# A change to a kernel

A Trainium2 kernel in Tile for eight cores. Each change is traced through the code before it is run; then its result is given, and at the end why.

## The kernel

This version passes the check below. Lines that stand in the diff are not repeated here, as marked.

~~~python
import concourse.bass as bass
import concourse.tile as tile
from concourse import mybir
BF = mybir.dt.bfloat16
F32 = mybir.dt.float32
ACTF = mybir.ActivationFunctionType
ALU = mybir.AluOpType
AX = mybir.AxisListType
NB = 2
S = 512
T = 4
D = 256
# ... lines 13 to 19 stand in the diff
    pass
def setup(tc, k, ins):
# ... lines 22 to 33 stand in the diff
        out=k.ident[:], in_=k.ident[:], compare_op=ALU.not_equal, fill=1.0,
        base=0, pattern=[[-1, 128]], channel_multiplier=1,
# ... lines 36 to 97 stand in the diff
    w1n = k.ov.tile([128, 18, D], BF, name="w1n", offset=38912)
    nc.sync.dma_start(out=w1n[:, 0:16, :], in_=ins["L0_ffn_W1"].rearrange("e i h -> i e h"))
# ... lines 100 to 111 stand in the diff
    wgn = k.stage.tile([16, D], BF, name="wgn")
    nc.sync.dma_start(out=wgn[:], in_=ins["L0_ffn_Wg"])
    ecb = c.tile([128, E], BF, name="ecb")
    nc.sync.dma_start(out=ecb[:], in_=ins["L0_ffn_bias_corr"].partition_broadcast(128))
    k.ecb = c.tile([128, E], F32, name="ecbf")
    nc.vector.tensor_copy(out=k.ecb[:], in_=ecb[:])
    k.wg = c.tile([128, 2, E], BF, name="wgT")
    ps = k.mm.tile([128, 1024], BF, name="mmps", tag="mm")
    for kk in range(2):
        nc.tensor.transpose(ps[:, kk * 16:(kk + 1) * 16], wgn[:, kk * 128:(kk + 1) * 128], k.ident[0:16, 0:16])
    nc.vector.tensor_copy(out=k.wg[:].rearrange("p k e -> p (k e)"), in_=ps[:, 0:32])
    k.w1 = c.tile([128, 18, 2, 128], BF, name="w1T")
    k.w2 = c.tile([128, 18, 2, 128], BF, name="w2T")
    n = 0
    order = [4, 0, 1, 2, 3]
    for g in order:
        e0, ne = g * 4, (4 if g < 4 else 2)
        for dst, src in ((k.w1, w1n), (k.w2, w2n)):
            ps = k.mm.tile([128, 8, 128], BF, name="mmps", tag="mm")
            for e in range(ne):
                for kk in range(2):
                    s = src[:, e0 + e, kk * 128:(kk + 1) * 128] if src is w1n else src[:, e0 + e, kk, :]
                    nc.tensor.transpose(ps[:, e * 2 + kk, :], s, k.ident[:])
            o = dst[:, e0:e0 + ne].rearrange("p e k i -> p (e k) i")
            if n % 2 == 0:
                nc.scalar.copy(out=o, in_=ps[:, 0:2 * ne])
# ... lines 138 to 143 stand in the diff
        out=k.lt[:], in_=k.lt[:], compare_op=ALU.is_gt, fill=0.0, base=0,
        pattern=[[1, 4], [-1, 4]], channel_multiplier=0,
    )
def setup_b(tc, k, ins):
    nc = tc.nc
    c = k.const
    wn = {}
    for nm in ("Wq", "Wk", "Wv", "Wg"):
        pool = k.stage if nm in ("Wq", "Wk") else c
# ... lines 153 to 170 stand in the diff
    wT = {}
    for nm in ("Wq", "Wk"):
        wT[nm] = k.stage.tile([128, 4, 2, 128], BF, name="T" + nm)
        ps = k.mm.tile([128, 8, 128], BF, name="mmps", tag="mm")
        for d in range(4):
            for kk in range(2):
                nc.tensor.transpose(ps[:, d * 2 + kk, :], wn[nm][:, kk, d * 128:(d + 1) * 128], k.ident[:])
        nc.scalar.copy(out=wT[nm][:].rearrange("p d k i -> p (d k) i"), in_=ps[:])
    k.M = c.tile([128, 2, D], BF, name="bM")
    for m in range(2):
        ps = k.mm.tile([128, 512], F32, name="mmps", tag="mm")
        for d in range(4):
            nc.tensor.matmul(
                ps[:, 0:D], lhsT=wT["Wq"][:, d, m, :], rhs=wT["Wk"][:, d].rearrange("p k i -> p (k i)"),
                start=d == 0, stop=d == 3,
# ... lines 186 to 205 stand in the diff
        out=k.cmask[:], in_=k.cmask[:], compare_op=ALU.is_ge, fill=-1e30, base=0,
        pattern=[[-1, 128]], channel_multiplier=1,
    )
def layernorm(tc, k, src, keep=False):
    nc = tc.nc
    st = k.small.tile([128, T, 6], F32, name="lnst")
    mv = k.small.tile([128, T, 2], F32, name="lnmv")
    for t in range(T):
        nc.vector.bn_stats(out=st[:, t, :], in_=src[:, t, :])
        nc.vector.bn_aggr(out=mv[:, t, :], in_=st[:, t, :])
    ve = k.small.tile([128, T], F32, name="lnve")
    nc.gpsimd.tensor_scalar(out=ve[:], in0=mv[:, :, 1], scalar1=EPS, scalar2=None, op0=ALU.add)
    rs = k.small.tile([128, T], F32, name="lnrs")
    nc.gpsimd.tensor_tensor(out=rs[:], in0=ve[:], in1=k.mhalf[:], op=ALU.pow)
    h = k.act.tile([128, T, D], BF, name="h")
    ps = k.mm.tile([128, 2, 512], BF, name="mmps", tag="mm")
    for t in range(T):
        nc.vector.tensor_scalar(
            out=h[:, t, :], in0=src[:, t, :], scalar1=mv[:, t, 0:1], scalar2=rs[:, t:t + 1],
            op0=ALU.subtract, op1=ALU.mult,
        )
        for kk in range(2):
            nc.tensor.transpose(ps[:, kk, t * 128:(t + 1) * 128], h[:, t, kk * 128:(kk + 1) * 128], k.ident[:])
    hT = k.act.tile([128, 2, 512], BF, name="hT")
    nc.scalar.copy(out=hT[:], in_=ps[:])
    return h, hT
def attn_a(tc, k, b):
    nc = tc.nc
    _, hT = layernorm(tc, k, k.xin[:, b])
    qT = k.act.tile([128, 4, 512], BF, name="qT", tag="a4b")
    kT = k.act.tile([128, 4, 512], BF, name="kT", tag="a4a")
    va = k.va[b]
    for t2 in range(2):
        ps = k.mm.tile([128, 2, D], F32, name="mmps", tag="mm")
        for t in range(2):
            for kk in range(2):
                tt = t2 * 2 + t
                nc.tensor.matmul(
                    ps[:, t, :], lhsT=hT[:, kk, tt * 128:(tt + 1) * 128], rhs=k.wv[:, kk, 512:768],
                    start=kk == 0, stop=kk == 1,
                )
        nc.vector.tensor_copy(
            out=va[:, 2 * t2:2 * t2 + 2, :, 0:16], in_=ps[:].rearrange("p t (h d) -> p t h d", d=16)
        )
    for hg in range(4):
        for dst, w, n in ((kT, k.wk, 4), (qT, k.wq, 0)):
            ps = k.mm.tile([128, 512], F32, name="mmps", tag="mm")
            for kk in range(2):
                nc.tensor.matmul(
                    ps[:], lhsT=w[:, kk, hg * 128:(hg + 1) * 128], rhs=hT[:, kk, :], start=kk == 0, stop=kk == 1
                )
            bias = k.qkb[:, n + hg:n + hg + 1]
            if n:
# ... lines 259 to 300 stand in the diff
                    nc.gpsimd.affine_select(
# ... lines 302 to 320 stand in the diff
        ps = k.mm.tile([128, 512], F32, name="mmps", tag="mm")
        for h in range(NH):
            hg, g = divmod(h, 4)
            if hg == 0:
# ... lines 325 to 333 stand in the diff
                    start=n == 0, stop=n == len(blocks) - 1,
                )
        pv = ps[:, 0:272].rearrange("p (h d) -> p h d", d=17)
        rl = k.small.tile([128, NH, 1], F32, name="rl")
        nc.vector.reciprocal(out=rl[:], in_=pv[:, :, 16:17])
        nc.vector.tensor_tensor(
            out=cx[:, i, :].rearrange("p (h d) -> p h d", d=16), in0=pv[:, :, 0:16],
            in1=rl[:].to_broadcast([128, NH, 16]), op=ALU.mult,
        )
        for kk in range(2):
            nc.tensor.transpose(cps[:, kk, i * 128:(i + 1) * 128], cx[:, i, kk * 128:(kk + 1) * 128], k.ident[:])
    cT = k.act.tile([128, 2, 512], BF, name="cT", tag="a2y")
    nc.scalar.copy(out=cT[:], in_=cps[:])
    x1 = k.resp.tile([128, T, D], F32, name="x1", tag="x", bufs=5)
    for t2 in range(2):
        ps = k.mm.tile([128, 2, D], F32, name="mmps", tag="mm")
        for t in range(2):
            tt = t2 * 2 + t
            for kk in range(2):
                nc.tensor.matmul(
                    ps[:, t, :], lhsT=cT[:, kk, tt * 128:(tt + 1) * 128], rhs=k.wout[:, kk, :],
                    start=kk == 0, stop=kk == 1,
                )
        nc.vector.tensor_tensor(
            out=x1[:, 2 * t2:2 * t2 + 2, :], in0=ps[:], in1=k.res[b][:, 2 * t2:2 * t2 + 2, :], op=ALU.add
        )
    return x1
def router(tc, k, hT):
    nc = tc.nc
    v = nc.vector
    sm = k.small
    ps = k.mm.tile([128, 512], F32, name="mmps", tag="mm")
    for t in range(T):
        for kk in range(2):
            nc.tensor.matmul(
                ps[:, t * E:(t + 1) * E], lhsT=hT[:, kk, t * 128:(t + 1) * 128], rhs=k.wg[:, kk, :],
                start=kk == 0, stop=kk == 1,
            )
    s = sm.tile([128, T, E], F32, name="rs")
    nc.scalar.activation(out=s[:].rearrange("p t e -> p (t e)"), in_=ps[:, 0:T * E], func=ACTF.Exp, scale=-1.0)
    v.tensor_scalar(out=s[:], in0=s[:], scalar1=1.0, scalar2=None, op0=ALU.add)
    v.reciprocal(out=s[:], in_=s[:])
    c = sm.tile([128, T, E], F32, name="rc")
    v.tensor_tensor(out=c[:], in0=s[:], in1=k.ecb[:].unsqueeze(1).to_broadcast([128, T, E]), op=ALU.add)
    c4 = c[:].rearrange("p t (g x) -> p (t g) x", x=4)
    hl = sm.tile([128, 2, T * 4, 2], F32, name="rhl")
    v.tensor_tensor(out=hl[:, 0], in0=c4[:, :, 0:2], in1=c4[:, :, 2:4], op=ALU.max)
    v.tensor_tensor(out=hl[:, 1], in0=c4[:, :, 0:2], in1=c4[:, :, 2:4], op=ALU.min)
    t1 = sm.tile([128, 3, T * 4], F32, name="rt1")
    v.tensor_tensor(out=t1[:, 0], in0=hl[:, 0, :, 0], in1=hl[:, 0, :, 1], op=ALU.min)
    v.tensor_tensor(out=t1[:, 1:3], in0=hl[:, :, :, 0], in1=hl[:, :, :, 1], op=ALU.max)
    v.tensor_tensor(out=t1[:, 0], in0=t1[:, 0], in1=t1[:, 2], op=ALU.max)
    gs = sm.tile([128, T, 4], F32, name="rgs")
    v.tensor_tensor(out=gs[:].rearrange("p t g -> p (t g)"), in0=t1[:, 0], in1=t1[:, 1], op=ALU.add)
    ga = gs[:].unsqueeze(3).to_broadcast([128, T, 4, 4])
    gb = gs[:].unsqueeze(2).to_broadcast([128, T, 4, 4])
    gt = sm.tile([128, T, 4, 4], F32, name="rgt")
    eq = sm.tile([128, T, 4, 4], F32, name="req")
    v.tensor_tensor(out=gt[:], in0=gb, in1=ga, op=ALU.is_gt)
    v.tensor_tensor(out=eq[:], in0=gb, in1=ga, op=ALU.is_equal)
    v.tensor_tensor(out=eq[:], in0=eq[:], in1=k.lt[:].unsqueeze(1).to_broadcast([128, T, 4, 4]), op=ALU.mult)
    v.tensor_tensor(out=gt[:], in0=gt[:], in1=eq[:], op=ALU.add)
    gm = sm.tile([128, T * 4], F32, name="rgm")
    v.tensor_reduce(out=gm[:], in_=gt[:].rearrange("p t a b -> p (t a) b"), axis=AX.X, op=ALU.add)
    v.tensor_scalar(out=gm[:], in0=gm[:], scalar1=1.5, scalar2=None, op0=ALU.is_lt)
    arr = sm.tile([128, T, 20], F32, name="rarr")
    v.memset(arr[:, :, 16:20], -3e38)
    v.tensor_tensor(
        out=arr[:, :, 0:16].rearrange("p t (g x) -> p t g x", x=4),
        in0=c[:].rearrange("p t (g x) -> p t g x", x=4),
        in1=gm[:].rearrange("p (t g) -> p t g", g=4).unsqueeze(3).to_broadcast([128, T, 4, 4]), op=ALU.mult,
    )
    m8 = sm.tile([128, T, 8], F32, name="rm8")
    for t in range(T):
        v.max(out=m8[:, t, :], in_=arr[:, t, 0:16])
    v.memset(m8[:, :, 4:8], -3e38)
    rp = sm.tile([128, T, 20], F32, name="rrp")
    for t in range(T):
        v.match_replace(out=rp[:, t, :], in_to_replace=m8[:, t, :], in_values=arr[:, t, :], imm_value=1e30)
    w = sm.tile([128, T, E], F32, name="rw")
    v.scalar_tensor_tensor(out=w[:], in0=rp[:, :, 0:16], scalar=1e29, in1=s[:], op0=ALU.is_ge, op1=ALU.mult)
    sw = sm.tile([128, T], F32, name="rsw")
# ... lines 416 to 430 stand in the diff
    for q in range(2):
        cwb = k.ov.tile([128, 8, 512], BF, name="cwb", tag="cwb", bufs=3, offset=38912)
        nc.sync.dma_start(
            out=cwb[:].rearrange("p e t -> p (e t)"),
            in_=dr[8 * q:8 * q + 8, :].rearrange("e t -> (e t)").partition_broadcast(128),
        )
        out.append(cwb)
    return out
def ffn(tc, k, x, out_dt=F32, post=None):
# ... lines 440 to 456 stand in the diff
        else:
            e0 = 2 * (ep % 4)
            nc.vector.tensor_tensor(out=hd[:], in0=r[:], in1=cwb[ep // 4][:, e0:e0 + 2, :], op=ALU.mult)
            nc.vector.tensor_tensor(out=hd[:], in0=hd[:], in1=r[:], op=ALU.mult)
# ... lines 461 to 467 stand in the diff
                )
# ... lines 469 to 475 stand in the diff
    h, hT = layernorm(tc, k, x[:])
    xb = k.resp.tile([128, T, D], F32, name="xb", tag="x", bufs=5)
    nc.gpsimd.tensor_tensor(out=xb[:], in0=x[:], in1=k.bo[:].unsqueeze(1).to_broadcast([128, T, D]), op=ALU.add)
    qp = k.act.tile([128, 2, 512], BF, name="qp", tag="a2x")
    for m in range(2):
        ps = k.mm.tile([128, 512], F32, name="mmps", tag="mm")
        for kk in range(2):
            nc.tensor.matmul(ps[:], lhsT=k.M[:, kk, m * 128:(m + 1) * 128], rhs=hT[:, kk, :], start=kk == 0, stop=kk == 1)
# ... lines 484 to 492 stand in the diff
                     start=True, stop=False, skip_group_check=True)
    for i in range(T):
        sl = slice(i * 128, (i + 1) * 128)
        for kk in range(2):
            nc.tensor.matmul(ps[:, i, :], lhsT=qp[:, kk, sl], rhs=hT[:, kk, sl], start=False, stop=kk == 1, skip_group_check=True)
    nm = k.small.tile([128, T], F32, name="bnm")
    nc.vector.tensor_reduce(out=nm[:], in_=ps[:], axis=AX.X, op=ALU.max)
    sc = 512 ** -0.5
    nc.vector.tensor_scalar(out=nm[:], in0=nm[:], scalar1=-sc, scalar2=None, op0=ALU.mult)
    pe = k.act.tile([128, T, 128], BF, name="bpe")
    sm = k.small.tile([128, T], F32, name="bsm")
    for i in range(T):
        nc.scalar.activation(out=pe[:, i, :], in_=ps[:, i, :], func=ACTF.Exp, bias=nm[:, i:i + 1], scale=sc, accum_out=sm[:, i:i + 1])
    nc.vector.reciprocal(out=sm[:], in_=sm[:])
    nc.vector.tensor_tensor(out=pe[:], in0=pe[:], in1=sm[:].unsqueeze(2).to_broadcast([128, T, 128]), op=ALU.mult)
    pt = k.mm.tile([128, 4, 128], BF, name="mmps", tag="mm")
    for i in range(T):
        nc.tensor.transpose(pt[:, i, :], pe[:, i, :], k.ident[:])
    for i in range(T):
        nc.vector.tensor_copy(out=at[:, i, i * 128:(i + 1) * 128], in_=pt[:, i, :])
    for pack in (((0, 0), (2, 384)), ((1, 0),)):
        ps = k.mm.tile([128, 512], F32, name="mmps", tag="mm")
        for n, (j, o) in enumerate(pack):
            w = 512 - 128 * (j + 1)
            q = slice(128 * (j + 1), 512)
# ... lines 518 to 524 stand in the diff
    g = k.act.tile([128, 2, 512], BF, name="bgT", tag="a2y")
    for m in range(2):
        ps = k.mm.tile([128, 512], F32, name="mmps", tag="mm")
# ... lines 528 to 540 stand in the diff
        ds = slice(d * 128, (d + 1) * 128)
        ps = k.mm.tile([128, 512], F32, name="mmps", tag="mm")
        for kk in range(2):
            nc.tensor.matmul(ps[:], lhsT=k.bwg[:, kk, ds], rhs=hT[:, kk, :], start=kk == 0, stop=kk == 1)
        nc.scalar.activation(out=th[:, d, :], in_=ps[:], func=ACTF.Tanh, bias=k.bg[:, d:d + 1], scale=0.5)
        ps = k.mm.tile([128, 512], F32, name="mmps", tag="mm")
        for kk in range(2):
            nc.tensor.matmul(ps[:], lhsT=k.bwv[:, kk, ds], rhs=g[:, kk, :], start=kk == 0, stop=False)
        nc.tensor.matmul(ps[:], lhsT=k.bv[:, ds], rhs=rsum[:], start=False, stop=True)
        nc.vector.scalar_tensor_tensor(out=oT[:, d, :], in0=th[:, d, :], scalar=1.0, in1=ps[:], op0=ALU.add, op1=ALU.mult)
    x3 = k.resp.tile([128, T, D], F32, name="x3", tag="x", bufs=5)
    for t2 in range(2):
        ps = k.mm.tile([128, 2, D], F32, name="mmps", tag="mm")
        for t in range(2):
            tt = 2 * t2 + t
            for d in range(4):
                nc.tensor.matmul(ps[:, t, :], lhsT=oT[:, d, tt * 128:(tt + 1) * 128], rhs=k.bwo[:, d, :], start=d == 0, stop=d == 3)
        sl = slice(2 * t2, 2 * t2 + 2)
        nc.vector.tensor_tensor(out=x3[:, sl, :], in0=ps[:], in1=xb[:, sl, :], op=ALU.add)
    return x3
def gather(tc, k, b, y, out):
    nc = tc.nc
    every = k.ov.tile([128, 8, T * D], BF, name=f"every{b}", offset=16384 * b)
    with tc.collective(replica_groups=[list(range(8))], shared_outs=[every[:]], sems=1) as cc:
        (recv,) = cc.sems
        cc.remote_dma_broadcast_einops(
            every[:], y[:].rearrange("p t d -> p (t d)"), remote_sem=recv, repeat="R p f -> S p R f"
        )
        cc.wait_inc(recv, 16, acquire=[every[:]])
    for r in range(8):
        q = nc.sync if r % 2 == 0 else nc.scalar
        q.dma_start(
            out=out[2 * r + b].rearrange("(t p) d -> p t d", p=128),
            in_=every[:, r, :].rearrange("p (t d) -> p t d", d=D),
        )
def kernel(tc, ins, outs):
    nc = tc.nc
    ins = {n: t[tuple(slice(None) for _ in t.shape)] for n, t in ins.items()}
    k = K()
    from contextlib import ExitStack
    with ExitStack() as es:
        P = lambda **a: es.enter_context(tc.tile_pool(**a))
        k.const = P(name="const", bufs=1)
        k.ov = P(name="ov", bufs=1)
        k.stage = P(name="stage", bufs=1)
        k.act = P(name="act", bufs=2)
        k.small = P(name="small", bufs=2)
# ... lines 588 to 607 stand in the diff
~~~

## The check

Each version is built for the chip and then run in the instruction-level simulator with its race detector on. The run must end, and the outputs must be finite and agree with the reference within bounds. A version can fail by a data race, a semaphore race, a deadlock, NaN or inf, wrong values, a read of memory that it has not written, or a refusal by the build. The simulator fills memory that was never written with NaN and refuses most reads of bytes that still belong to an earlier tile. Tile gives a tile its slot at its first write; tiles of one tag take their slots in the order in which the code first writes them, while other ready work may be reordered; a deadlock over slots is found when the kernel is built.

## Change 1, to the kernel above

~~~diff
--- before.py
+++ after.py
@@ -13,7 +13,8 @@
 NH = 16
 E = 16
 EPS = 1e-5
-LW = 256
+LO = (0, 256, 640, 512)
+GO = (0, 512, 1024, 896)
 def input_shard_spec():
     return {"L0_attn_a_x": (("core_a", "core_b", "hbm"), None, None)}
 class K:
@@ -22,12 +23,11 @@
     nc = tc.nc
     c = k.const
     k.xin = c.tile([128, NB, T, D], BF, name="xin")
-    for b in range(NB):
-        nc.sync.dma_start(
-            out=k.xin[:, b], in_=ins["L0_attn_a_x"][b].rearrange("(t p) d -> p t d", p=128)
-        )
     wqkv = c.tile([128, 2, 768], BF, name="wqkv")
+    xv = ins["L0_attn_a_x"].rearrange("b (t p) d -> b p t d", p=128)
+    nc.sync.dma_start(out=k.xin[:, 0], in_=xv[0])
     nc.scalar.dma_start(out=wqkv[:], in_=ins["L0_attn_a_w_qkv"].rearrange("(k p) n -> p k n", p=128))
+    nc.sync.dma_start(out=k.xin[:, 1], in_=xv[1])
     k.ident = c.tile([128, 128], BF, name="ident")
     nc.gpsimd.memset(k.ident[:], 0.0)
     nc.gpsimd.affine_select(
@@ -36,62 +36,71 @@
     )
     k.mhalf = c.tile([128, T], F32, name="mhalf")
     nc.gpsimd.memset(k.mhalf[:], -0.5)
-    def bcast(ap, n, name, q):
-        t = c.tile([128, n], BF, name=name)
-        q.dma_start(out=t[:], in_=ap.partition_broadcast(128))
-        return t
+    k.band = c.tile([128, 192], BF, name="band")
+    nc.gpsimd.memset(k.band[:], 1.0)
+    nc.gpsimd.affine_select(
+        out=k.band[:], in_=k.band[:], compare_op=ALU.is_ge, fill=0.0, base=0,
+        pattern=[[1, 192]], channel_multiplier=-1,
+    )
+    nc.gpsimd.affine_select(
+        out=k.band[:], in_=k.band[:], compare_op=ALU.is_ge, fill=0.0, base=64,
+        pattern=[[-1, 192]], channel_multiplier=1,
+    )
+    k.band2 = c.tile([128, 320], BF, name="band2")
+    nc.vector.tensor_copy(out=k.band2[:, 0:128], in_=k.band[:, 0:128])
+    nc.vector.tensor_copy(out=k.band2[:, 128:320], in_=k.band[:])
+    bqkv = ins["L0_attn_a_b_qkv"]
     qkb = c.tile([128, 8], BF, name="qkb")
-    nc.gpsimd.memset(qkb[:], 0.0)
-    bqkv = ins["L0_attn_a_b_qkv"]
-    for g in range(4):
-        src = bqkv[0:512].rearrange("(qk t g d) -> g d (qk t)", qk=2, t=4, g=4)
-        with nc.allow_non_contiguous_dma("small bias"):
-            nc.gpsimd.dma_start(out=qkb[32 * g:32 * g + 16, :], in_=src[g])
+    nc.vector.memset(qkb[:], 0.0)
+    src = bqkv[0:512].rearrange("(qk t g d) -> g d (qk t)", qk=2, t=4, g=4)
+    with nc.allow_non_contiguous_dma("small bias"):
+        for g in range(4):
+            nc.sync.dma_start(out=qkb[32 * g:32 * g + 16, :], in_=src[g])
     k.qkb = c.tile([128, 8], F32, name="qkbf")
     nc.vector.tensor_scalar(out=k.qkb[:, 0:4], in0=qkb[:, 0:4], scalar1=0.25, scalar2=None, op0=ALU.mult)
     nc.vector.tensor_copy(out=k.qkb[:, 4:8], in_=qkb[:, 4:8])
     k.wq = c.tile([128, 2, 512], BF, name="wqpad")
     k.wk = c.tile([128, 2, 512], BF, name="wkpad")
-    nc.gpsimd.memset(k.wq[:], 0.0)
-    nc.gpsimd.memset(k.wk[:], 0.0)
     for kk in range(2):
-        nc.vector.tensor_scalar(
-            out=k.wq[:, kk].rearrange("p (h d) -> p h d", d=32)[:, :, 0:16],
-            in0=wqkv[:, kk, 0:256].rearrange("p (h d) -> p h d", d=16),
-            scalar1=0.25, scalar2=None, op0=ALU.mult,
-        )
-        nc.vector.tensor_copy(
-            out=k.wk[:, kk].rearrange("p (h d) -> p h d", d=32)[:, :, 0:16],
-            in_=wqkv[:, kk, 256:512].rearrange("p (h d) -> p h d", d=16),
-        )
+        for dst, o, sc in ((k.wk, 256, 1.0), (k.wq, 0, 0.25)):
+            nc.vector.tensor_scalar(
+                out=dst[:, kk].rearrange("p (h r d) -> p h r d", r=2, d=16),
+                in0=wqkv[:, kk, o:o + 256].rearrange("p (h d) -> p h d", d=16).unsqueeze(2).to_broadcast([128, NH, 2, 16]),
+                scalar1=sc, scalar2=None, op0=ALU.mult,
+            )
     k.wv = wqkv
+    k.va = [c.tile([128, T, NH, 17], BF, name=f"va{b}") for b in range(NB)]
+    for b in range(NB):
+        nc.vector.memset(k.va[b][:].rearrange("p t h d -> p (t h) d")[:, :, 16:17], 1.0)
+    k.pt = [k.ov.tile([128, 4, 896], BF, name=f"ptl{n}", offset=n * 7168) for n in range(4)]
+    k.ptl = [[k.pt[(3 * b + g) % 4] for g in range(3)] for b in range(NB)]
+def setup2(tc, k, ins):
+    nc = tc.nc
+    c = k.const
+    for p in k.pt:
+        for j in range(3):
+            nc.gpsimd.memset(p[:, :, LO[j] + 192:LO[j] + 256], 0.0)
+    bqkv = ins["L0_attn_a_b_qkv"]
     k.wout = c.tile([128, 2, D], BF, name="wout")
-    nc.scalar.dma_start(out=k.wout[:], in_=ins["L0_attn_a_w_out"].rearrange("(k p) n -> p k n", p=128))
-    k.boutb = bcast(ins["L0_attn_a_b_out"], D, "boutb", nc.scalar)
+    nc.sync.dma_start(out=k.wout[:], in_=ins["L0_attn_a_w_out"].rearrange("(k p) n -> p k n", p=128))
+    boutb = c.tile([128, D], BF, name="boutb")
+    nc.sync.dma_start(out=boutb[:], in_=ins["L0_attn_a_b_out"].partition_broadcast(128))
     bvc = c.tile([128, 2], BF, name="bvc")
     with nc.allow_non_contiguous_dma("small bias"):
-        nc.gpsimd.dma_start(out=bvc[:], in_=bqkv[512:768].rearrange("(k p) -> p k", p=128))
+        nc.sync.dma_start(out=bvc[:], in_=bqkv[512:768].rearrange("(k p) -> p k", p=128))
     bvb = c.tile([128, 2, 128], BF, name="bvb")
     nc.vector.tensor_copy(out=bvb[:], in_=bvc[:].unsqueeze(2).to_broadcast([128, 2, 128]))
     ps = k.mm.tile([128, 512], F32, name="mmps", tag="mm")
     for kk in range(2):
         nc.tensor.matmul(ps[:, 0:D], lhsT=bvb[:, kk, :], rhs=k.wout[:, kk, :], start=kk == 0, stop=kk == 1)
     k.b1 = c.tile([128, D], F32, name="b1")
-    nc.vector.tensor_tensor(out=k.b1[:], in0=ps[:, 0:D], in1=k.boutb[:], op=ALU.add)
+    nc.vector.tensor_tensor(out=k.b1[:], in0=ps[:, 0:D], in1=boutb[:], op=ALU.add)
     k.res = [k.resp.tile([128, T, D], F32, name=f"resA{b}", tag="x", bufs=5) for b in range(NB)]
     for b in range(NB):
         nc.gpsimd.tensor_tensor(
             out=k.res[b][:], in0=k.xin[:, b],
             in1=k.b1[:].unsqueeze(1).to_broadcast([128, T, D]), op=ALU.add,
         )
-    k.va = [c.tile([128, T, NH, 17], BF, name=f"va{b}") for b in range(NB)]
-    pt = [k.ov.tile([128, 4, 3 * LW + 128], BF, name=f"ptl{n}", offset=n * 7168) for n in range(4)]
-    k.ptl = [[pt[(3 * b + g) % 4] for g in range(3)] for b in range(NB)]
-    for b in range(NB):
-        nc.gpsimd.memset(k.va[b][:], 1.0)
-    for p in pt:
-        for j in range(3):
-            nc.gpsimd.memset(p[:, :, j * LW + 192:(j + 1) * LW], 0.0)
 def setup_ffn(tc, k, ins):
     nc = tc.nc
     c = k.const
@@ -100,12 +109,12 @@
     nc.sync.dma_start(out=w1n[:, 16:18, :], in_=ins["L0_ffn_Ws1"].rearrange("(e i) h -> i e h", e=2))
     w2n = k.ov.tile([128, 18, 2, 128], BF, name="w2n", offset=38912 + 9216)
     for m in range(2):
-        nc.scalar.dma_start(
+        nc.sync.dma_start(
             out=w2n[:, 0:16, m, :],
             in_=ins["L0_ffn_W2"].rearrange("e (m p) i -> m p e i", p=128)[m],
         )
     for m in range(2):
-        nc.scalar.dma_start(
+        nc.sync.dma_start(
             out=w2n[:, 16:18, m, :],
             in_=ins["L0_ffn_Ws2"].rearrange("(m p) (e i) -> m p e i", p=128, e=2)[m],
         )
@@ -138,6 +147,10 @@
             else:
                 nc.vector.tensor_copy(out=o, in_=ps[:, 0:2 * ne])
             n += 1
+    k.cwt = [c.tile([128, T, 128], BF, name=f"rcw{n}") for n in range(2)]
+    k.ncw = 0
+    for t in k.cwt:
+        nc.gpsimd.memset(t[:], 0.0)
     k.lt = c.tile([128, 4, 4], F32, name="ltm")
     nc.gpsimd.memset(k.lt[:], 1.0)
     nc.gpsimd.affine_select(
@@ -153,18 +166,17 @@
         wn[nm] = pool.tile([128, 2, 512], BF, name="b" + nm)
         nc.sync.dma_start(out=wn[nm][:], in_=ins["L0_attn_b_" + nm].rearrange("(k p) n -> p k n", p=128))
     k.bwv, k.bwg = wn["Wv"], wn["Wg"]
-    wo = k.stage.tile([128, 4, D], BF, name="bWo")
-    nc.sync.dma_start(out=wo[:], in_=ins["L0_attn_b_Wo"].rearrange("(k p) n -> p k n", p=128))
-    k.bwo = c.tile([128, 4, D], BF, name="bWoh")
-    nc.gpsimd.tensor_scalar(out=k.bwo[:], in0=wo[:], scalar1=0.5, scalar2=None, op0=ALU.mult)
+    k.bwo = c.tile([128, 4, D], BF, name="bWo")
+    nc.sync.dma_start(out=k.bwo[:], in_=ins["L0_attn_b_Wo"].rearrange("(k p) n -> p k n", p=128))
     cols = k.stage.tile([128, 3, 4], BF, name="bcols")
     with nc.allow_non_contiguous_dma("small bias"):
         for n, nm in enumerate(("bq", "bk", "bg")):
-            nc.gpsimd.dma_start(out=cols[:, n, :], in_=ins["L0_attn_b_" + nm].rearrange("(d p) -> p d", p=128))
+            nc.sync.dma_start(out=cols[:, n, :], in_=ins["L0_attn_b_" + nm].rearrange("(d p) -> p d", p=128))
     k.bg = c.tile([128, 4], F32, name="bbg")
     nc.vector.tensor_scalar(out=k.bg[:], in0=cols[:, 2, :], scalar1=0.5, scalar2=None, op0=ALU.mult)
-    k.bv = c.tile([1, 512], BF, name="bbv")
-    nc.sync.dma_start(out=k.bv[:], in_=ins["L0_attn_b_bv"].rearrange("(o n) -> o n", o=1))
+    k.bv = c.tile([128, 512], BF, name="bbv")
+    nc.gpsimd.memset(k.bv[:], 0.0)
+    nc.sync.dma_start(out=k.bv[0:1, :], in_=ins["L0_attn_b_bv"].rearrange("(o n) -> o n", o=1))
     bo = c.tile([128, D], BF, name="bbo")
     nc.sync.dma_start(out=bo[:], in_=ins["L0_attn_b_bo"].partition_broadcast(128))
     k.bo = bo
@@ -186,20 +198,28 @@
             )
         nc.vector.tensor_copy(out=k.M[:, m, :], in_=ps[:, 0:D])
     k.u = c.tile([128, 2], F32, name="bu")
-    k.w = c.tile([128, 2], BF, name="bw")
-    k.c0 = c.tile([1, 1], F32, name="bc0")
+    k.w = c.tile([128, 2, 128], BF, name="bw")
+    k.c0 = c.tile([128, 1], F32, name="bc0")
+    bqb = k.stage.tile([128, 4, 128], BF, name="bqb")
+    nc.vector.tensor_copy(out=bqb[:], in_=cols[:, 0, :].unsqueeze(2).to_broadcast([128, 4, 128]))
     for dst, nm, bcol in ((k.u, "Wk", 0), (k.w, "Wq", 1)):
         for m in range(2):
             ps = k.mm.tile([128, 512], F32, name="mmps", tag="mm")
             for d in range(4):
                 nc.tensor.matmul(ps[:, 0:1], lhsT=wT[nm][:, d, m, :], rhs=cols[:, bcol, d:d + 1], start=d == 0, stop=d == 3)
-            nc.vector.tensor_copy(out=dst[:, m:m + 1], in_=ps[:, 0:1])
+            if nm == "Wk":
+                nc.vector.tensor_copy(out=dst[:, m:m + 1], in_=ps[:, 0:1])
+            else:
+                nc.vector.tensor_copy(out=dst[:, m, :], in_=ps[:, 0:1].to_broadcast([128, 128]))
     ps = k.mm.tile([128, 512], F32, name="mmps", tag="mm")
     for d in range(4):
-        nc.tensor.matmul(ps[0:1, 0:1], lhsT=cols[:, 0, d:d + 1], rhs=cols[:, 1, d:d + 1], start=d == 0, stop=d == 3)
-    nc.vector.tensor_copy(out=k.c0[:], in_=ps[0:1, 0:1])
+        nc.tensor.matmul(ps[:, 0:1], lhsT=bqb[:, d, :], rhs=cols[:, 1, d:d + 1], start=d == 0, stop=d == 3)
+    nc.vector.tensor_copy(out=k.c0[:], in_=ps[:, 0:1])
     k.ones = c.tile([128, 128], BF, name="ones")
     nc.gpsimd.memset(k.ones[:], 1.0)
+    k.row0 = c.tile([128, 128], BF, name="row0")
+    nc.gpsimd.memset(k.row0[:], 0.0)
+    nc.gpsimd.memset(k.row0[0:1, :], 1.0)
     k.cmask = c.tile([128, 128], BF, name="cmask")
     nc.gpsimd.memset(k.cmask[:], 0.0)
     nc.gpsimd.affine_select(
@@ -259,42 +279,32 @@
                 nc.vector.tensor_scalar(out=dst[:, hg, :], in0=ps[:], scalar1=bias, scalar2=None, op0=ALU.add)
             else:
                 nc.scalar.activation(out=dst[:, hg, :], in_=ps[:], func=ACTF.Identity, bias=bias)
-    GO = (0, 512, 896, 1152)
     ptg = k.ov.tile([128, 4, 1280], BF, name=f"ptg{b}", offset=28672)
     for hg in range(4):
         packs = (((0, 512, 0),), ((1, 384, 0), (3, 128, 384)), ((2, 256, 0),)) if hg == 0 else (
-            ((0, 192, 0), (1, 192, 192)), ((2, 192, 0), (3, 128, 192)))
+            ((0, 192, 0), (1, 192, 192)), ((3, 128, 0), (2, 192, 128)))
         dst = ptg if hg == 0 else k.ptl[b][hg - 1]
         for pack in packs:
-            for hp in range(2):
-                ps = k.big.tile([128, 2, 512], F32, name="bigps", tag="big")
+            w = pack[-1][1] + pack[-1][2]
+            for g in range(4):
+                ps = k.mm.tile([128, 512], F32, name="mmps", tag="mm")
+                r = slice(32 * g, 32 * g + 16)
                 for j, n, o in pack:
-                    for hh in range(2):
-                        g = hp * 2 + hh
-                        r = slice(32 * g, 32 * g + 16)
-                        nc.tensor.matmul(
-                            ps[:, hh, o:o + n], lhsT=kT[r, hg, j * 128:(j + 1) * 128],
-                            rhs=qT[r, hg, j * 128:j * 128 + n], start=True, stop=True,
-                            tile_position=(32 * g, 0),
-                        )
-                hs = slice(hp * 2, hp * 2 + 2)
+                    nc.tensor.matmul(
+                        ps[:, o:o + n], lhsT=kT[r, hg, j * 128:(j + 1) * 128],
+                        rhs=qT[r, hg, j * 128:j * 128 + n], start=True, stop=True,
+                        tile_position=(32 * g, 0),
+                    )
                 if hg == 0:
-                    for j, n, o in pack:
-                        nc.scalar.activation(
-                            out=dst[:, hs, GO[j]:GO[j] + n], in_=ps[:, :, o:o + n], func=ACTF.Exp
-                        )
+                    o0 = GO[pack[0][0]]
+                    nc.scalar.activation(out=dst[:, g, o0:o0 + w], in_=ps[:, 0:w], func=ACTF.Exp)
+                elif pack[1][1] == 192:
+                    nc.scalar.activation(
+                        out=dst[:, g, 0:512].rearrange("p (j n) -> p j n", j=2)[:, :, 0:192],
+                        in_=ps[:, 0:384].rearrange("p (j n) -> p j n", j=2), func=ACTF.Exp,
+                    )
                 else:
-                    j0 = pack[0][0]
-                    if pack[1][1] == 192:
-                        nc.scalar.activation(
-                            out=dst[:, hs, j0 * LW:(j0 + 2) * LW].rearrange("p h (j n) -> p h j n", j=2)[:, :, :, 0:192],
-                            in_=ps[:, :, 0:384].rearrange("p h (j n) -> p h j n", j=2), func=ACTF.Exp,
-                        )
-                    else:
-                        for j, n, o in pack:
-                            nc.scalar.activation(
-                                out=dst[:, hs, j * LW:j * LW + n], in_=ps[:, :, o:o + n], func=ACTF.Exp
-                            )
+                    nc.scalar.activation(out=dst[:, g, 512:832], in_=ps[:, 0:320], func=ACTF.Exp)
             if hg == 0:
                 for j, n, o in pack:
                     v = dst[:, :, GO[j]:GO[j] + 128]
@@ -302,19 +312,17 @@
                         out=v, in_=v, compare_op=ALU.is_ge, fill=0.0, base=0,
                         pattern=[[0, 4], [1, 128]], channel_multiplier=-1,
                     )
+            elif pack[1][1] == 192:
+                for g2 in range(2):
+                    v = dst[:, 2 * g2:2 * g2 + 2, 0:512].rearrange("p h (j n) -> p h j n", j=2)[:, :, :, 0:192]
+                    nc.vector.tensor_tensor(
+                        out=v, in0=v, in1=k.band[:].unsqueeze(1).unsqueeze(1).to_broadcast([128, 2, 2, 192]), op=ALU.mult
+                    )
             else:
-                for j, n, o in pack:
-                    v = dst[:, :, j * LW:j * LW + 128]
-                    nc.gpsimd.affine_select(
-                        out=v, in_=v, compare_op=ALU.is_ge, fill=0.0, base=0,
-                        pattern=[[0, 4], [1, 128]], channel_multiplier=-1,
-                    )
-                    m = 128 if j < 3 else 64
-                    v = dst[:, :, j * LW + 64:j * LW + 64 + m]
-                    nc.gpsimd.affine_select(
-                        out=v, in_=v, compare_op=ALU.is_ge, fill=0.0, base=0,
-                        pattern=[[0, 4], [-1, m]], channel_multiplier=1,
-                    )
+                v = dst[:, :, 512:832]
+                nc.vector.tensor_tensor(
+                    out=v, in0=v, in1=k.band2[:].unsqueeze(1).to_broadcast([128, 4, 320]), op=ALU.mult
+                )
     cx = k.act.tile([128, T, D], BF, name="cx", tag="a2x")
     cps = k.mm.tile([128, 2, 512], BF, name="mmps", tag="mm")
     for i in range(T):
@@ -325,9 +333,9 @@
                 blocks = [(ptg[:, g, GO[j] + (i - j) * 128:GO[j] + (i - j + 1) * 128], j) for j in range(i + 1)]
             else:
                 p = k.ptl[b][hg - 1]
-                blocks = [(p[:, g, i * LW:i * LW + 128], i)]
+                blocks = [(p[:, g, LO[i]:LO[i] + 128], i)]
                 if i:
-                    blocks.append((p[:, g, (i - 1) * LW + 128:i * LW], i - 1))
+                    blocks.append((p[:, g, LO[i - 1] + 128:LO[i - 1] + 256], i - 1))
             for n, (lhs, j) in enumerate(blocks):
                 nc.tensor.matmul(
                     ps[:, h * 17:(h + 1) * 17], lhsT=lhs, rhs=va[:, j, h, :],
@@ -416,15 +424,16 @@
     v.tensor_reduce(out=sw[:], in_=w[:], axis=AX.X, op=ALU.add)
     v.tensor_scalar(out=sw[:], in0=sw[:], scalar1=1e-20, scalar2=None, op0=ALU.add)
     v.reciprocal(out=sw[:], in_=sw[:])
-    cw = sm.tile([128, T, E], BF, name="rcw")
+    cw = k.cwt[k.ncw % 2]
+    k.ncw += 1
     v.scalar_tensor_tensor(
-        out=cw[:], in0=w[:], scalar=2.5, in1=sw[:].unsqueeze(2).to_broadcast([128, T, E]), op0=ALU.mult, op1=ALU.mult
+        out=cw[:, :, 0:E], in0=w[:], scalar=2.5, in1=sw[:].unsqueeze(2).to_broadcast([128, T, E]), op0=ALU.mult, op1=ALU.mult
     )
-    pt = k.mm.tile([16, 512], BF, name="mmps", tag="mm")
+    pt = k.mm.tile([128, 512], BF, name="mmps", tag="mm")
     for t in range(T):
         nc.tensor.transpose(pt[:, t * 128:(t + 1) * 128], cw[:, t, :], k.ident[:])
     cwT = sm.tile([16, 512], BF, name="rcwT")
-    v.tensor_copy(out=cwT[:], in_=pt[:])
+    v.tensor_copy(out=cwT[:], in_=pt[0:16, :])
     dr = k.dram.tile([16, 512], BF, name="cwd")
     nc.sync.dma_start(out=dr[:], in_=cwT[:])
     out = []
@@ -440,17 +449,17 @@
     nc = tc.nc
     h, hT = layernorm(tc, k, x[:])
     cwb = router(tc, k, hT)
-    acc = k.accp.tile([128, T, D], F32, name="acc")
+    acc = [k.mm.tile([128, 2, D], F32, name="mmps", tag="mm") for _ in range(2)]
     order = [8] + list(range(8))
     for n, ep in enumerate(order):
-        ps = k.big.tile([128, 2, 512], F32, name="bigps", tag="big")
+        r = k.hid.tile([128, 2, 512], BF, name="hr")
         for e in range(2):
+            ps = k.mm.tile([128, 512], F32, name="mmps", tag="mm")
             for kk in range(2):
                 nc.tensor.matmul(
-                    ps[:, e, :], lhsT=k.w1[:, ep * 2 + e, kk, :], rhs=hT[:, kk, :], start=kk == 0, stop=kk == 1
+                    ps[:], lhsT=k.w1[:, ep * 2 + e, kk, :], rhs=hT[:, kk, :], start=kk == 0, stop=kk == 1
                 )
-        r = k.hid.tile([128, 2, 512], BF, name="hr")
-        nc.scalar.activation(out=r[:], in_=ps[:], func=ACTF.Relu)
+            nc.scalar.activation(out=r[:, e, :], in_=ps[:], func=ACTF.Relu)
         hd = k.hid.tile([128, 2, 512], BF, name="hd")
         if ep == 8:
             nc.vector.tensor_tensor(out=hd[:], in0=r[:], in1=r[:], op=ALU.mult)
@@ -461,7 +470,7 @@
         for t in range(T):
             for e in range(2):
                 nc.tensor.matmul(
-                    acc[:, t, :], lhsT=hd[:, e, t * 128:(t + 1) * 128],
+                    acc[t // 2][:, t % 2, :], lhsT=hd[:, e, t * 128:(t + 1) * 128],
                     rhs=k.w2[:, ep * 2 + e].rearrange("p m h -> p (m h)"),
                     start=(n == 0 and e == 0 and t % 2 == 0), stop=(n == 8 and e == 1),
                     skip_group_check=True,
@@ -469,7 +478,7 @@
     y = k.resp.tile([128, T, D], out_dt, name="xf", tag="x" if out_dt == F32 else "xo", bufs=5 if out_dt == F32 else 2)
     for t2 in range(2):
         sl = slice(2 * t2, 2 * t2 + 2)
-        nc.vector.tensor_tensor(out=y[:, sl, :], in0=acc[:, sl, :], in1=x[:, sl, :], op=ALU.add)
+        nc.vector.tensor_tensor(out=y[:, sl, :], in0=acc[t2][:], in1=x[:, sl, :], op=ALU.add)
     return y
 def attn_b(tc, k, b, x):
     nc = tc.nc
@@ -484,9 +493,9 @@
         nc.scalar.activation(out=qp[:, m, :], in_=ps[:], func=ACTF.Identity, bias=k.u[:, m:m + 1])
     ps = k.mm.tile([128, 512], F32, name="mmps", tag="mm")
     for kk in range(2):
-        nc.tensor.matmul(ps[0:1, :], lhsT=k.w[:, kk:kk + 1], rhs=hT[:, kk, :], start=kk == 0, stop=kk == 1)
-    rT = k.small.tile([1, 512], BF, name="brT")
-    nc.vector.tensor_scalar(out=rT[:], in0=ps[0:1, :], scalar1=k.c0[:], scalar2=None, op0=ALU.add)
+        nc.tensor.matmul(ps[:], lhsT=k.w[:, kk, :], rhs=hT[:, kk, :], start=kk == 0, stop=kk == 1)
+    rT = k.act.tile([128, 512], BF, name="brT")
+    nc.vector.tensor_scalar(out=rT[:], in0=ps[:], scalar1=k.c0[:], scalar2=None, op0=ALU.add)
     at = k.ov.tile([128, 4, 512], BF, name=f"bat{b}", offset=28672 + 4096 * b)
     ps = k.mm.tile([128, 4, 128], F32, name="mmps", tag="mm")
     nc.tensor.matmul(ps[:], lhsT=k.ident[:], rhs=k.cmask[:].unsqueeze(1).to_broadcast([128, 4, 128]),
@@ -518,7 +527,7 @@
             for kk in range(2):
                 nc.tensor.matmul(ps[:, o:o + w], lhsT=hT[:, kk, j * 128:(j + 1) * 128], rhs=qp[:, kk, q],
                                  start=kk == 0, stop=False)
-            nc.tensor.matmul(ps[:, o:o + w], lhsT=k.ones[0:1, :], rhs=rT[:, q], start=False, stop=True)
+            nc.tensor.matmul(ps[:, o:o + w], lhsT=k.row0[:], rhs=rT[:, q], start=False, stop=True)
         for j, o in pack:
             w = 512 - 128 * (j + 1)
             nc.vector.tensor_copy(out=at[:, j, 128 * (j + 1):512], in_=ps[:, o:o + w])
@@ -528,13 +537,13 @@
         for j in range(T):
             nc.tensor.matmul(ps[:, j * 128:512], lhsT=h[:, j, m * 128:(m + 1) * 128], rhs=at[:, j, j * 128:512],
                              start=j == 0, stop=j == T - 1, skip_group_check=True)
-        nc.scalar.copy(out=g[:, m, :], in_=ps[:])
+        nc.scalar.mul(out=g[:, m, :], in_=ps[:], mul=0.5)
     ps = k.mm.tile([128, 512], F32, name="mmps", tag="mm")
     for j in range(T):
-        nc.tensor.matmul(ps[0:1, j * 128:512], lhsT=k.ones[:, 0:1], rhs=at[:, j, j * 128:512],
+        nc.tensor.matmul(ps[:, j * 128:512], lhsT=k.ones[:], rhs=at[:, j, j * 128:512],
                          start=j == 0, stop=j == T - 1, skip_group_check=True)
-    rsum = k.small.tile([1, 512], BF, name="brs")
-    nc.vector.tensor_copy(out=rsum[:], in_=ps[0:1, :])
+    rsum = k.act.tile([128, 512], BF, name="brs")
+    nc.scalar.mul(out=rsum[:], in_=ps[:], mul=0.5)
     th = k.act.tile([128, 4, 512], BF, name="bth", tag="a4a")
     oT = k.act.tile([128, 4, 512], BF, name="boT", tag="a4b")
     for d in range(4):
@@ -588,20 +597,18 @@
         k.resp = P(name="resp", bufs=2)
         k.hid = P(name="hid", bufs=3)
         k.dram = P(name="dramp", bufs=2, space=bass.MemoryType.DRAM)
-        k.mm = P(name="mm", bufs=2, space=bass.MemoryType.PSUM)
-        k.big = P(name="big", bufs=2, space=bass.MemoryType.PSUM)
-        k.accp = P(name="accp", bufs=1, space=bass.MemoryType.PSUM)
+        k.mm = P(name="mm", bufs=8, space=bass.MemoryType.PSUM)
         setup(tc, k, ins)
         x = [None, None]
+        setup2(tc, k, ins)
         x[0] = attn_a(tc, k, 0)
         setup_ffn(tc, k, ins)
         x[1] = attn_a(tc, k, 1)
         x[0] = ffn(tc, k, x[0])
         setup_b(tc, k, ins)
+        x[0] = attn_b(tc, k, 0, x[0])
         x[1] = ffn(tc, k, x[1])
-        x[0] = attn_b(tc, k, 0, x[0])
         x[1] = attn_b(tc, k, 1, x[1])
-        y = ffn(tc, k, x[0], BF)
-        gather(tc, k, 0, y, outs[0])
-        y = ffn(tc, k, x[1], BF)
-        gather(tc, k, 1, y, outs[0])
+        for b in range(NB):
+            y = ffn(tc, k, x[b], BF)
+            gather(tc, k, b, y, outs[0])
~~~

### Trace

1. Hunks, in order.
 - Constants: `LW` gives way to `LO`; `GO` becomes a global.
 - setup: the `xin` DMAs are written out, with the `wqkv` DMA between them. New `band`, `band2`. `qkb` DMAs go to sync. `wq`/`wk` are filled by broadcast instead of memset. `va` is memset only in column 16. The `ptl` tiles are created here.
 - setup2 (new): zero gaps of `ptl`, `wout`, `boutb`, `b1`, `res`.
 - setup_ffn: queue changes; `cwt` pair zeroed.
 - setup_b: `bwo` unscaled, `bv` [128,512], `w` [128,2,128], `c0` [128,1], `bqb`, `row0`.
 - attn_a: one bank per head, merged Exp, local masks by multiply.
 - router: 128-wide transposes.
 - ffn: `acc` is two tiles of tag "mm".
 - attn_b: full-width matmuls, 0.5 moved.
 - kernel: `mm` bufs=8, `big` and `accp` gone, call order changed.

2. Names. `k.boutb` is gone; its only reader now uses the local `boutb`. `LW` has no reader left in the added lines. `k.pt` is set in `setup` and read in `setup2`, called right after. `k.cwt` and `k.ncw` are set in `setup_ffn`, which precedes the first `ffn`. `bqkv` is bound again in `setup2`.

3. wq/wk fill: 512 = 16 heads × 2 × 16, so every byte is written, and rows 16–31 of each 32-block duplicate the head. Do the duplicates reach the scores? The matmuls read `r = slice(32 * g, 32 * g + 16)`, so never. `qkb` rows 16–31 are zero from the vector memset. 0.25 on q and 1.0 on k match the old scaling.

4. va: column 16 is set to 1.0 over 64 (t,h) pairs. Columns 0:16 come from `va[:, 2 * t2:2 * t2 + 2, :, 0:16]`, t2=0 and 1, covering t=0..3. No byte is read unwritten.

5. Local layout. Pack 1 writes 0:192 and 256:448. Pack 2 is `((3, 128, 0), (2, 192, 128))`, w=128+192=320, written to 512:832: j=3 at 512=LO[3], j=2 at 640=LO[2], ending 832. Zero gaps: 192:256, 448:512, 832:896. Reads for i=1: 256:384 and 128:256; i=2: 640:768 and 384:512; i=3: 512:640 and 768:896. Each range is covered by Exp output plus a gap. The tile width 896 × 4 × 2 B = 7168 fits the spacing of 7168.

6. Global layout. Pack j=0: 0:512. Pack (1,3): o0=512, w=384+128=512, so j=1 at 512:896 and j=3 at 896:1024=GO[3]. Pack j=2: 1024:1280. The reads `GO[j] + (i - j) * 128` end at 896 for j=1,i=3, at 1024 for j=3, at 1280 for j=2. Consistent with width 1280.

7. Band. The first select keeps n−k≥0, the second 64−n+k≥0, so 0≤n−k≤64. The old code kept n≥k on 0:128 and n−64≤k from column 64, the same set. `band2` is band[0:128] for j=3 and band for j=2, matching step 5's order. The multiply views have at most three free dims, [2,2,192], like the router's `gt` shape. Could a masked entry be inf, making inf×0 NaN? Exp follows a quarter-scaled product of layer-normed activations, and unmasked entries are already exponentiated without max subtraction; far too small to overflow on ordinary data.

8. PSUM collision of row tiles: heads g at row position 32g run concurrently. Each g draws its own `ps` of 512 fp32 = one whole bank, and both j in it share one row tile. The Trainium skill (PSUM page) says different row tiles may not write one bank at once; separate live tiles satisfy that, and reuse waits for the Exp reader. Each start=True in one bank clears bits but not data, and neither group accumulates later.

9. Eight slots: can `acc` jam tag "mm"? If slots rotated strictly, `acc` held through nine experts would block. The old code answers this: with bufs=2, `cps` stayed open while `ps` for i=1,2,3 all used the other slot, so allocation is from free slots. In ffn live tiles are 2 acc plus hidden banks, well under 8. Every other point holds at most a few. 8 × 2 KiB fills PSUM exactly.

10. acc bits: acc[0] holds t=0,1. t=0,e=0 starts and clears the bank; t=1,e=0 has start False and meets clear bits, so overwrites; all later ones add. acc[1] likewise for t=2,3. The final add reads `acc[t2][:]`, whose halves are t=2·t2 and 2·t2+1. Right.

11. Router: `cw[:, t, :]` is 128 wide; 16:128 come from the gpsimd zero memset and 0:16 from `scalar_tensor_tensor`. The transpose gives 128 rows, and only `pt[0:16, :]` is copied. `cwt` is reused on the third call, ordered by Tile.

12. attn_b. `w` columns are identical, so every row of ps equals r; `c0` equals bq·bk on all partitions because `bqb` repeats bq over 128 columns. `row0` has ones only in row 0, so the product is rT row 0 on every output row. `bv` is zero below row 0, so bv·rsum uses row 0 alone, and other rsum rows are finite sums. `g` and `rsum` both carry 0.5, hence (th+1)·ps is halved exactly as `bwo`·0.5 did.

13. Slots of tag "x" (5) in the new order: resA0, resA1, x1, x1, xf0, xb0, x3, xf1, xb1, x3. In code order the peak is three live: x1(1), xf0, xb0, then x1(1), xb0, x3(0), later x3(0), xf1, xb1, then x3(0), xb1, x3(1). Tag "xo" is unchanged. `bat0` at 28672 follows `ptg1`'s last read; `every1` at 16384:32768 follows `bat0`.

14. DMA queues: bias loads moved from gpsimd to sync. Sync cannot cast. The inputs' dtype is not printed, but `b_out`, `bv` and `bo` already went to BF tiles through scalar and sync, so the remaining biases are presumably bf16 too; the residual is small.

15. SBUF bytes per partition: const 50752, stage 9752, act 38912, resp 24576, hid 12288, ov 63488 (38912+3·8192), small 7840. Sum 207608, against about 212992 (208 KiB). Small-tile rounding adds some hundreds of bytes. It fits with about 5 KB left.

16. Weighing: no fault found. The riskiest new access is the 768:896 read for i=3, closed by the memset at `LO[j] + 192:LO[j] + 256` with j=2. Residual risks are the SBUF margin and the moved bias DMAs. The forecast is a pass.

Verdict before the run: it passes the check (chance of passing: 86 in 100).

### Result

The version read memory that it had not written, or went out of bounds.

~~~text
concourse.bass_interp.WorkerFailure: Worker process crashed during simulation: 1 (exit code 1), 2 (exit code 1), 3 (exit code 1), 4 (exit code 1), 5 (exit code 1), 6 (exit code 1), 7 (exit code 1), 8 (exit code 1)
Worker 1 raised RuntimeError: Attempt to read data for psum tensor mmps_330 (id: 29) accessed memory that's potentially conflicting with
- mmps_268 (line 290, id: 13)
(The other workers' errors are in this exception's `raised`, and on stderr.)
~~~

## Trying a fix

The message refuses a read of `mmps_330` because bytes in it still belong to `mmps_268`, drawn at line 290, the score bank of `attn_a`. Change 1 turned the second local pack into `((3, 128, 0), (2, 192, 128))`, so `pack[1][1]` is 192 for both local packs. The `pack[1][1] == 192` branch therefore takes this pack too. Its matmuls write columns 0:320, but the Exp reads `ps[:, 0:384]`; columns 320:384 are left from an earlier score tile. The 17th score tile, 16 ids after the first as 29 is after 13, is the first such bank. The same test also picks the wrong mask, and 512:832 would never be filled. The reordered pack line set it off. A repair must tell the packs apart: `pack[0][1]` is 192 or 128. Both tests need it; keeping the order preserves the merged 320-wide Exp.

~~~diff
--- before.py
+++ after.py
@@ -299,5 +299,5 @@
                     o0 = GO[pack[0][0]]
                     nc.scalar.activation(out=dst[:, g, o0:o0 + w], in_=ps[:, 0:w], func=ACTF.Exp)
-                elif pack[1][1] == 192:
+                elif pack[0][1] == 192:
                     nc.scalar.activation(
                         out=dst[:, g, 0:512].rearrange("p (j n) -> p j n", j=2)[:, :, 0:192],
@@ -313,5 +313,5 @@
                         pattern=[[0, 4], [1, 128]], channel_multiplier=-1,
                     )
-            elif pack[1][1] == 192:
+            elif pack[0][1] == 192:
                 for g2 in range(2):
                     v = dst[:, 2 * g2:2 * g2 + 2, 0:512].rearrange("p h (j n) -> p h j n", j=2)[:, :, :, 0:192]
~~~

The second local pack now reaches the 320-wide Exp and the `band2` multiply, so each read equals what was written and 512:832 is filled. No tile or byte is added. Both else branches run for the first time, and the rest of the kernel has not been simulated: `acc` in the shared tag "mm" begins its second half with `start=False` on bytes of an earlier tile. The earlier kernel reused `acc` in the same way, so a pass is likely. Chance of passing: 84 in 100.

The patched version passed the check.

The pass confirms that the two `pack[0][1] == 192` tests close the fault and that no second fault was hidden behind it; the patched version was not run on a chip. It is a cure: the program now takes the 320-wide Exp and the `band2` multiply, and nothing of the change is given up. "reused `acc` in the same way" is loose: the earlier `acc` had its own pool, `accp`. No run tested either hunk alone.

## Why change 1 failed

A branch may read and fill only what the matmuls of its own pack supply, so where the branches have fixed columns, as the two local ones do, the value that selects between them must differ between the packs. The code's own arithmetic decides this. Before the change the second local pack was `((2, 192, 0), (3, 128, 192))`, and the 128 in `pack[1][1]` kept it out of the two-block branch.

A chip would be harmed: by the code, the Exp overwrites j=0 and j=1 in `dst`, and 512:832 of the local tiles is read without ever being written.

The trace in hindsight. Step 5 went wrong: "Pack 2 is `((3, 128, 0), (2, 192, 128))`, w=128+192=320, written to 512:832". It took the destination from the `else` line without evaluating the condition above it.

The same step's "Each range is covered by Exp output plus a gap" is therefore false for j=2 and j=3. Step 7 repeated the assumption: `band2` "matching step 5's order" concerns a multiply that never executes in the failing version, since its mask branch uses the same test. Step 16 then named the 768:896 read as closed by the memset, though the memset covers only 832:896 and 768:832 has no writer there.

The patched version makes the layout of step 5 true as it was written.

To carry over. When a change reorders a tuple or list, evaluate every condition that indexes it with the new values, for each entry, before trusting which branch a read or write sits in. Then compare columns written with columns read in the branch actually taken.
